# A change to a kernel

A Trainium2 kernel in raw Bass for eight cores. Each change is traced through the code before it is run; then its result is given, and at the end why.

## The inputs

From the reference program:

~~~python
kernel_name = 'mk_adj_preln_d2_adj_r2_b9fc50'
~~~

The reference program's inputs, by name, type and shape, before any split over the cores:

~~~text
x: float32 [8, 1024, 128]
adj: float32 [8, 1024, 1024]
L0_gnn_fc_w: float32 [128, 1024]
L0_gnn_fc_b: float32 [1024]
L0_gnn_q_w: float32 [128, 1]
L0_gnn_q_b: float32 [1]
L0_gnn_k_w: float32 [128, 1]
L0_gnn_k_b: float32 [1]
L0_gnn_fp_w: float32 [1024, 128]
L0_gnn_fp_b: float32 [128]
L1_gnn_w_se: float32 [3, 128]
L1_gnn_b_se: float32 [3]
L1_gnn_conv1_w: float32 [128, 128, 1]
L1_gnn_bn1_g: float32 [128]
L1_gnn_bn1_b: float32 [128]
L1_gnn_bn1_m: float32 [128]
L1_gnn_bn1_v: float32 [128]
L1_gnn_conv2_w: float32 [128, 128, 17]
L1_gnn_bn2_g: float32 [128]
L1_gnn_bn2_b: float32 [128]
L1_gnn_bn2_m: float32 [128]
L1_gnn_bn2_v: float32 [128]
L1_gnn_w_msg: float32 [128, 128]
L1_gnn_b_msg: float32 [128]
L1_gnn_w_ih: float32 [384, 256]
L1_gnn_b_ih: float32 [384]
L1_gnn_w_hh: float32 [384, 128]
L1_gnn_b_hh: float32 [384]
~~~

## The kernel

This version passes the check below. Parts that the changes do not touch are left out, as marked.

~~~python
import math
from contextlib import ExitStack
import numpy as np
import concourse.bass as bass
from concourse import mybir
F32 = mybir.dt.float32
F32R = mybir.dt.float32r
ALU = mybir.AluOpType
ACT = mybir.ActivationFunctionType
AX = mybir.AxisListType
CORES = 8
P = 128
N, D, H, S = 1024, 128, 8, 3
T = N // P
HALF = N // 2
QUARTER = N // 4
W = D + 1
# ... lines 18 to 28 left out
RING = 16
R_ROWS = 2
PARTS = ((0, 5), (5, T))
FIRST_PARTS = ((0, T // 2), (T // 2, T))
JOBS = [(0, *part) for part in FIRST_PARTS] + [(h, 0, T) for h in range(1, H - 2)] + [(h, *part) for part in PARTS for h in (H - 2, H - 1)]
JOB_OF_HEAD = [[job[0] for job in JOBS].index(h) for h in range(H)]
JOBS_DONE = (len(JOBS) - 2, len(JOBS))
ROWS_PROD, ROWS_SQ_N, ROWS_SQ_M = (0, 4), (32, 2), (64, 2)
FEATURES = 96
# ... lines 38 to 47 stand in the diff
for _name, _cols in (("kq_w", 2), ("ident", P), ("fcb", H), ("qk_b", 2), ("bn", 8), ("b_gate", 6), ("b_dist", 2),
                     ("dist_scale", 2), ("minus_lo", 2), ("fp_b", D), ("b_msg", D)):
# ... lines 50 to 59 left out
def build(nc, x, adj_t_in, fc_t_in, fp_in, vecs_in, late_in, raw_in, out, r_dram):
    with ExitStack() as ctx:
        def sb(name, shape, dt=F32):
            return ctx.enter_context(nc.sbuf_tensor(name, shape, dt))
        def sem(name):
            return ctx.enter_context(nc.semaphore(name))
        with nc.sbuf_tensor("ring", [P, RING, N], F32) as ring, nc.sbuf_tensor("adj_t", [P, T, N], F32) as adj_t, \
                nc.sbuf_tensor("x_in", [P, T, D], F32) as x_in, nc.sbuf_tensor("h0", [P, T, D], F32) as h0:
# ... lines 68 to 73 left out
        msg_lo = sb("msg_lo", [P, T, D], F32R)
        msg_hi = sb("msg_hi", [P, T, D], F32R)
        h0_t = sb("h0_t", [P, N])
        x_conv_hi = sb("x_conv_hi", [P, N], F32R)
        with nc.sbuf_tensor("y", [P, T, D], F32) as y:
            pass
        pair_hi, pair_lo = sb("pair_hi", [P, PLANE], F32R), sb("pair_lo", [P, PLANE], F32R)
        with nc.sbuf_tensor("values0", [P, T, W], F32) as values0, nc.sbuf_tensor("values1", [P, T, W], F32) as values1:
            pass
        values = [values0, values1]
        h1_hi, h1_lo = sb("h1_hi", [P, T * W], F32R), sb("h1_lo", [P, T * W], F32R)
        with nc.sbuf_tensor("values2", [P, T, W], F32) as values2:
# ... lines 86 to 88 left out
        with nc.sbuf_tensor("r_row0", [P, N], F32) as r_row0:
            pass
        feat = sb("feat", [P, P, T], F32R)
        with nc.sbuf_tensor("r_row1", [P, N], F32) as r_row1:
            pass
# ... lines 94 to 100 stand in the diff
        p_col = sb("p_col", [P, T, H])
        v_col = sb("v_col", [P, T, H])
# ... lines 103 to 108 left out
        w_kq, w_val = w_all[:, 0:KQ], w_all[:, KQ:].rearrange("p (h d) -> p h d", h=2)
        kq_sum_rep = sb("kq_sum_rep", [P, P])
# ... lines 111 to 117 stand in the diff
        ones = sb("ones", [P, P])
        minus_half = sb("minus_half", [P, T])
# ... lines 120 to 122 left out
        with nc.sbuf_tensor("fc_t", [P, H, D], F32) as fc_t, nc.sbuf_tensor("fp", [P, H, D], F32) as fp:
# ... lines 124 to 129 left out
        w_ih_lo = sb("w_ih_lo", [P, 2, 3 * D], F32R)
        conv_hi = sb("conv_hi", [P, 2, PLANE], F32R)
# ... lines 132 to 137 stand in the diff
        layer1 = sb("layer1", [P, 3, N])
        x1 = layer1[:, 0, :].rearrange("p (t d) -> p t d", t=T)
        h1 = layer1[:, 1, :].rearrange("p (t d) -> p t d", t=T)
        h1_t = layer1[:, 2, :]
        raw = layer1[:, :, :].rearrange("p k n -> p (k n)")[:, 0:RAW_COLS]
        taps_raw, ih_raw = raw[:, 0:TAPS * D], raw[:, TAPS * D:RAW_COLS]
        kern = [ring[:, m, :] for m in range(T)]
        msg_dist = ring[:, 12:14, :].rearrange("p k n -> p (k n)")[:, 0:T * MSG_COLS].rearrange("p (t c) -> p t c", t=T)
        msg, coords = msg_dist[:, :, 0:D], msg_dist[:, :, D:MSG_COLS].rearrange("p t c -> p c t")
# ... lines 147 to 150 left out
        feat_l, feat_r = feat[:, 0:4 * S + 4, :], feat[:, SIDE:SIDE + 4 * S + 4, :]
        kern_hi = [kern_hi_tiles[:, m, :] for m in range(T)]
# ... lines 153 to 159 stand in the diff
        step, kept = ring[:, 0, :], ring[:, 1, :]
        out_t = ring[:, 2, :]
# ... lines 162 to 171 left out
        def vec(name):
            return vecs[:, VEC[name][0]:VEC[name][1]]
        ident, bn = vec("ident"), vec("bn").rearrange("p (l v) -> p l v", l=2)
        b_gate_in = vec("b_gate").rearrange("p (s g) -> p s g", s=2)
        b_dist, dist_scale, minus_lo = vec("b_dist"), vec("dist_scale"), vec("minus_lo")
        w_msg, conv1_w, w_dist, w_hh = (late[:, a:b] for a, b in (LATE["w_msg"], LATE["conv1"], LATE["w_dist"],
                                                                 LATE["w_hh"]))
        banks = ctx.enter_context(nc.psum_tensor("banks", [P, 8, HALF], F32))
# ... lines 180 to 182 left out
        slot_b = bank_pair(6)
        r0_ps = [banks[:, 2, :], banks[:, 5, :]]
        w_kq_ps, bias_ps = banks[:, 5, :].rearrange("p (h c) -> p h c", h=H), banks[:, 4, 0:H]
        w_first_ps = banks[:, 0, 0:2 * D]
        kt_ps, km_ps = banks[0:H, 0, 2 * P:3 * P], banks[:, 0, 3 * P:3 * P + H]
# ... lines 188 to 193 stand in the diff
        msg_banks = [banks[:, b, 0:3 * MSG_COLS].rearrange("p (k c) -> p k c", k=3) for b in (6, 7, 2)]
        sums_ps = [banks[:, b, :].rearrange("p (e i) -> p e i", e=2) for b in (3, 6)]
        odd_ps = [banks[:, b, 0:WIDE] for b in (0, 7)]
        dist_ps = [bank_pair(1), bank_pair(4)]
# ... lines 198 to 205 stand in the diff
            return o_ps[j % 2][:, i // 3, (i % 3) * W:(i % 3 + 1) * W]
        x_loaded = [sem(f"x_loaded{i}") for i in range(2)]
        vecs_loaded = [sem(f"vecs_loaded{i}") for i in range(2)]
# ... lines 209 to 212 left out
        kq_sum_rep_ready, fp_acc_ready = sem("kq_sum_rep_ready"), sem("fp_acc_ready")
        ln_shift_ready = sem("ln_shift_ready")
        w_product, bout_product = sem("w_product"), sem("bout_product")
# ... lines 216 to 234 left out
        tile_filled, tile_used = sem("tile_filled"), sem("tile_used")
        rden_ready, head_added, y_ready = sem("rden_ready"), sem("head_added"), sem("y_ready")
        x_half_ready, y_tanh_ready, x1_ready = sem("x_half_ready"), sem("y_tanh_ready"), sem("x1_ready")
        h1_turned, h1_t_ready = sem("h1_turned"), sem("h1_t_ready")
        h1_biased_ready = sem("h1_biased_ready")
        x1_blocks_ready, x1_t_loaded = sem("x1_blocks_ready"), sem("x1_t_loaded")
        w_msg_dist_ready, b_diag_ready, b_coord_product = sem("w_msg_dist_ready"), sem("b_diag_ready"), sem("b_coord_product")
        b_msg_dist_ready, feat_clear = sem("b_msg_dist_ready"), sem("feat_clear")
        squares_ready, sq_ready, feat_hi_ready, feat_ready = sem("squares_ready"), sem("sq_ready"), sem("feat_hi_ready"), sem("feat_ready")
        feat_turned, dist_ready = sem("feat_turned"), sem("dist_ready")
        conv1_product, conv_raw_ready = sem("conv1_product"), sem("conv_raw_ready")
        conv_filled, conv_hi_ready, conv_lo_ready = sem("conv_filled"), sem("conv_hi_ready"), sem("conv_lo_ready")
        msg_product, msg_added, msg_ready = sem("msg_product"), sem("msg_added"), sem("msg_ready")
        dist_product, kern_ready, masked_ready = sem("dist_product"), sem("kern_ready"), sem("masked_ready")
        msg_hi_ready, msg_split = sem("msg_hi_ready"), sem("msg_split")
        kern_hi_ready, kern_split = sem("kern_hi_ready"), sem("kern_split")
# ... lines 251 to 256 left out
        h1_hi_ready, h1_split = sem("h1_hi_ready"), sem("h1_split")
        w_hh_hi_ready, w_hh_split = sem("w_hh_hi_ready"), sem("w_hh_split")
        gate_h_product, gate_r_product = sem("gate_h_product"), sem("gate_r_product")
        gate_z_product, gate_n_product = sem("gate_z_product"), sem("gate_n_product")
        gh_ready, r_ready, rgh_ready = sem("gh_ready"), sem("r_ready"), sem("rgh_ready")
# ... lines 262 to 268 stand in the diff
            return buf[:, i * HALF:(i + 1) * HALF]
        def tile_slot(j, t):
            return (T * j + t) % RING
        def token_columns(part):
            return slice(PARTS[part][0] * P, PARTS[part][1] * P)
        def pieces(part):
            a, b = PARTS[part][0] * P, PARTS[part][1] * P
# ... lines 276 to 282 stand in the diff
            return T * 2 * (h // 2) + T * (t // (T // 2)) + 2 * (t % (T // 2)) + h % 2 + 1
        blk = ctx.enter_context(nc.Block())
        def load_x(eng, part):
            span = slice(*LN_PARTS[0][part])
            eng.dma_start(x_in[:, span, :], x[:, span, :]).then_inc(x_loaded[part], 16)
        @blk.sync
        def _(sp):
            load_x(sp, 0)
            sp.dma_start(vecs[:, 0:VEC_FIRST], vecs_in[:, 0:VEC_FIRST]).then_inc(vecs_loaded[0], 16)
            for i in range(2):
                sp.dma_start(half(fc_t.rearrange("p h i -> p (h i)"), i), half(fc_t_in, i)).then_inc(fc_loaded[i], 16)
            sp.dma_start(fp.rearrange("p h d -> p (h d)"), fp_in).then_inc(fp_loaded, 16)
            sp.dma_start(vecs[:, VEC_FIRST:], vecs_in[:, VEC_FIRST:]).then_inc(vecs_loaded[1], 16)
            for i in range(T // 2):
                sp.dma_start(adj_t[:, 2 * i:2 * i + 2, :], adj_t_in[:, 2 * i:2 * i + 2, :]).then_inc(adj_loaded[i], 16)
            sp.wait_ge(r_stored, 16)
            for h in range(1, H):
                if h >= R_ROWS:
                    sp.wait_ge(tile_filled, T * JOB_OF_HEAD[h - R_ROWS + 1])
                sp.dma_start(r_row[h % R_ROWS][:, :], r_dram[h:h + 1, :].to_broadcast([P, N]))\
                  .then_inc(r_loaded[h % R_ROWS], 16)
# ... lines 304 to 316 stand in the diff
            for i in range(len(gate_z_pieces)):
                sp.wait_ge(out_stored[i], 16)
        @blk.gpsimd
        def _(pool):
            pool.memset(ones[:, :], 1.0).then_inc(consts_ready, 1)
            pool.memset(minus_half[:, :], -0.5).then_inc(consts_ready, 1)
            def rstd(layer, part):
                s, span = ln[layer], slice(*LN_PARTS[layer][part])
                pool.wait_ge(s["s_mv"], part + 1)
                pool.tensor_scalar(s["var"][:, span], s["mv"][:, span, 1], EPS, None, ALU.add).then_inc(s["s_var"], 1)
# ... lines 327 to 348 left out
        def _(pe):
# ... lines 350 to 382 left out
            def pair_values(k):
# ... lines 384 to 386 left out
                cols = slice(k // 2 * 2 * D, (k // 2 + 1) * 2 * D)
# ... lines 388 to 421 left out
            pe.transpose(kt_ps, k_part[:, :], ident).then_inc(k_part_turned, 1)
            other_value_weights(6, H)
            pe.wait_ge(k_diag_ready, 1)
            pe.matmul(km_ps, ones[0:H, :], k_diag[:, :], start=True, stop=True).then_inc(k_max_spread, 1)
# ... lines 426 to 431 left out
            def turn_query_rows():
                pe.wait_ge(r_col_ready, 1)
                pe.wait_ge(values_ready, T)
# ... lines 435 to 447 stand in the diff
                    pe.wait_ge(values_ready, T * H)
                a, b = PARTS[part]
                for t in range(a, b):
                    last = pe.transpose(block(h1_turn_ps[part], t - a), h1[:, t, :], ident)
                last.then_inc(h1_turned, 1)
            def attend(j, side):
                h, first, end = JOBS[j]
# ... lines 455 to 482 left out
            def messages(part):
                pe.wait_ge(h1_t_ready, part + 1)
                for a, b, g in MSG_GROUPS[part]:
                    for t in range(a, b):
                        last = pe.matmul(msg_banks[g][:, t - a, :], block(h1_t, t), w_msg_dist[:, :], start=True, stop=True)
                    last.then_inc(msg_product, 1)
            def first_conv(part):
                if part == 1:
                    pe.wait_ge(conv_hi_ready, 1)
                project(conv1_ps, conv1_w, part, P, conv1_product)
            def turn_features(part):
                pe.wait_ge(feat_clear, 3)
                pe.wait_ge(feat_ready, part + 1)
                a, b = PARTS[part]
                for t in range(a, b):
                    last = pe.transpose(block(turned_ps[part], t - a), feat.bitcast(F32)[:, :, t], ident)
                last.then_inc(feat_turned, 1)
            def convolve(i, side):
                at, odd_at = i * QUARTER, (-1, QUARTER - 2)[i]
                even, mixed, odd = sums_ps[i][:, 0, :], sums_ps[i][:, 1, :], odd_ps[i]
                def product(n, ps, w, v, first=False):
                    for work in side.get(n, ()):
                        work()
                    return pe.matmul(ps, w, v, start=first, stop=False, skip_group_check=True)
                n = 0
                for j in range(EVEN_TAPS):
                    for w in (conv2_hi, conv2_lo):
                        product(n, even, w[:, 2 * j, :], conv_hi[:, 0, at + j:at + j + QUARTER], n == 0)
                        n += 1
                for j in range(1, ODD_TAPS + 1):
                    for w in (conv2_hi, conv2_lo):
                        product(n, odd, w[:, 2 * j - 1, :], conv_hi[:, 1, odd_at + j:odd_at + j + WIDE], n == 2 * EVEN_TAPS)
                        n += 1
                pe.wait_ge(conv_lo_ready, i + 1)
                for j in range(EVEN_TAPS):
                    product(n, even, conv2_hi[:, 2 * j, :], conv_lo[:, 0, at + j:at + j + QUARTER])
                    n += 1
                for j in range(1, ODD_TAPS + 1):
                    product(n, odd, conv2_hi[:, 2 * j - 1, :], conv_lo[:, 1, odd_at + j:odd_at + j + WIDE])
                    n += 1
                pe.wait_ge(pads_ready, 2)
                pe.wait_ge(tap_sum_split, 1)
                pe.wait_ge(pair_hi_ready, i + 1)
                for j in range(EVEN_TAPS):
                    for hi in (True, False):
                        w = (conv2_hi if hi else conv2_lo)[:, 0, :] if j == 0 else (tap_sum_hi if hi else tap_sum_lo)[:, j - 1, :]
                        product(n, mixed, w, pair_hi[:, at + j:at + j + QUARTER])
                        n += 1
                pe.wait_ge(pair_split, i + 1)
                for j in range(EVEN_TAPS):
                    w = conv2_hi[:, 0, :] if j == 0 else tap_sum_hi[:, j - 1, :]
                    last = product(n, mixed, w, pair_lo[:, at + j:at + j + QUARTER])
                    n += 1
                last.then_inc(conv2_product, 1)
            def distances(m):
                if m == 0:
                    pe.wait_ge(dist_ready, 4)
                elif m == 1:
                    pe.wait_ge(conv_hi_ready, 2)
                else:
                    pe.wait_ge(kern_ready, m - 1)
                for i in range(2):
                    last = pe.matmul(half(dist_ps[m % 2], i), block(dist_l, m), half(dist_r, i), start=True, stop=True)
                last.then_inc(dist_product, 1)
            def pass_messages(m):
# ... lines 548 to 559 stand in the diff
                                         stop=(m == T - 1 and n == len(terms) - 1), skip_group_check=True)
                if m == T - 1:
# ... lines 562 to 584 left out
            pe.wait_ge(h1_t_ready, 1)
            pe.wait_ge(head_added, JOBS_DONE[0])
            first_conv(0)
            messages(0)
            pe.wait_ge(conv_filled, 1)
# ... lines 590 to 606 stand in the diff
            gate(gate_n_ps, from_in(2, 0), from_in(2, 1), gate_n_product, by_halves=True)
            for i, (cols, slot) in enumerate(gate_z_pieces):
                if i == 2:
                    pe.wait_ge(gh_ready, 1)
                terms = hidden(1) + from_in(1, 0) + from_in(1, 1)
# ... lines 612 to 615 left out
        def _(act):
            def copy(dst, src):
                return act.activation(dst, src, ACT.Copy)
# ... lines 619 to 673 left out
            for k in range(-1, H - 2):
                if k >= 0:
                    scale_pair(k)
                else:
# ... lines 678 to 681 left out
                    copy(w_val_hi, w_rest).then_inc(w_val_hi_ready, 1)
                if k == 2:
                    act.wait_ge(bout_product, 1)
                    copy(b_msg_dist[:, D:MSG_COLS], b_coord_ps).then_inc(b_msg_dist_ready, 1)
                    copy(b_out[:, :], bout_ps).then_inc(b_out_ready, 1)
                    act.wait_ge(raw_loaded, 16)
                    copy(conv2_hi[:, :, :].rearrange("p k o -> p (k o)"), taps_raw).then_inc(split_hi_ready, 1)
                elif k == 3:
                    copy(w_ih_hi[:, :, :].rearrange("p i n -> p (i n)"), ih_raw).then_inc(split_hi_ready, 1)
                    act.wait_ge(late_loaded, 16)
                    copy(w_hh_hi[:, :], w_hh).then_inc(w_hh_hi_ready, 1)
            def tanh_y(part):
                act.wait_ge(head_added, JOBS_DONE[part])
                span = slice(*PARTS[part])
                act.activation(y_tanh[:, span, :], y[:, span, :], ACT.Tanh, scale=0.5).then_inc(y_tanh_ready, 1)
# ... lines 697 to 702 stand in the diff
                                      conv1_ps[:, cols].rearrange("p (i e) -> p e i", e=2), ACT.Relu,
                                      bias=bn_aff[:, 0, 1:2], scale=bn_aff[:, 0, 0:1])
# ... lines 705 to 710 left out
            def split_pairs_hi(part):
                a, b = token_columns(part).start // 2, token_columns(part).stop // 2
                act.wait_ge(pair_ready, part + 1)
                copy(pair_hi[:, EDGE + a:EDGE + b], pair_raw[:, a:b]).then_inc(pair_hi_ready, 1)
            def copy_features(part):
# ... lines 716 to 723 stand in the diff
            copy(tap_sum_hi[:, :, :], tap_sum).then_inc(tap_sum_hi_ready, 1)
            act.wait_ge(tile_filled, T * len(JOBS))
            act.activation(feat[:, :, :], ones[:, None, 0:T].to_broadcast([P, P, T]), ACT.Copy, scale=0.0).then_inc(feat_clear, 1)
            act.wait_ge(feat_clear, 1)
            act.activation(feat_l[:, Q_HI - 2:Q_HI, :], ones[:, None, 0:T].to_broadcast([P, 2, T]), ACT.Copy, scale=-0.5)
            act.activation(feat_r[:, Q_HI:Q_LO + 1, :], ones[:, None, 0:T].to_broadcast([P, 2, T]), ACT.Copy, scale=-0.5)\
# ... lines 730 to 735 stand in the diff
            conv_input_raw(0)
            for buf in (pair_hi, pair_lo):
                for at in (0, PLANE - EDGE):
                    last = act.activation(buf[:, at:at + EDGE], ones[:, 0:EDGE], ACT.Copy, scale=0.0)
# ... lines 740 to 755 stand in the diff
            def conv_hi_part(i):
                act.wait_ge(conv2_added, i + 1)
# ... lines 758 to 772 stand in the diff
            act.wait_ge(gate_h_product, 1)
            act.activation(gh_half[:, :], gate_h_ps, ACT.Identity, bias=b_gate[:, 2:3], scale=0.5).then_inc(gh_ready, 1)
# ... lines 775 to 782 left out
            for i, (cols, slot) in enumerate(gate_z_pieces):
                act.wait_ge(gate_z_product, i + 1)
                act.activation(z_gate[:, cols], slot, ACT.Tanh, bias=b_gate[:, 1:2], scale=0.5).then_inc(z_tanh_ready, 1)
        @blk.vector
        def _(dve):
# ... lines 788 to 835 left out
            dve.tensor_scalar(k_diag[:, :], ident[0:H, 0:H], k_max[:, 0:1], None, ALU.mult).then_inc(k_diag_ready, 1)
            dve.wait_ge(k_max_spread, 1)
            dve.wait_ge(b_sum_ready, 1)
            dve.tensor_tensor(q_shift[:, :], km_ps, b_sum[:, :], ALU.add).then_inc(q_shift_ready, 1)
            dve.wait_ge(q_shift_ready, 1)
            dve.tensor_tensor(r_col[:, :, :].rearrange("p h t -> p t h"), kq_sb[:, :, H:KQ],
                              q_shift[:, None, :].to_broadcast([P, T, H]), ALU.add).then_inc(q_shifted, 1)
            dve.wait_ge(q_shifted, 1)
            dve.tensor_scalar(r_col[:, :, :], r_col[:, :, :], 0.0, None, ALU.max).then_inc(q_ready, 1)
            dve.tensor_tensor(k_low[:, :, :], kq_sb[:, :, 0:H], km_ps[:, None, :].to_broadcast([P, T, H]), ALU.subtract)\
               .then_inc(k_low_ready, 1)
# ... lines 847 to 858 stand in the diff
                dve.tensor_tensor(y[:, :, :], y[:, :, :], b_out[:, None, :].to_broadcast([P, T, D]), ALU.add)\
                   .then_inc(y_ready, 1)
            def score_tiles(j):
                h, first, end = JOBS[j]
                cols = slice(first * P, end * P)
# ... lines 864 to 869 left out
                for t in range(T):
                    if j == 0 and t % 2 == 0:
                        dve.wait_ge(adj_loaded[t // 2], 16)
                    if T * j + t >= RING:
                        dve.wait_ge(tile_used, T * j + t + 1 - RING)
# ... lines 875 to 878 left out
            def add_head(j):
                h, first, end = JOBS[j]
# ... lines 881 to 899 left out
            def late_biases():
                dve.wait_ge(bn_step, 2)
                dve.tensor_tensor(bn_aff[:, :, 0], bn[:, :, 0], bn_tmp[:, :, 1], ALU.mult).then_inc(bn_step, 1)
                dve.wait_ge(bn_step, 3)
                dve.tensor_tensor(bn_tmp[:, :, 0], bn[:, :, 2], bn_aff[:, :, 0], ALU.mult).then_inc(bn_step, 1)
                dve.tensor_scalar(bn_minus[:, :], bn_aff[:, 1, 0:1], -1.0, None, ALU.mult)
                dve.wait_ge(bn_step, 4)
                dve.tensor_tensor(bn_aff[:, :, 1], bn[:, :, 1], bn_tmp[:, :, 0], ALU.subtract).then_inc(bias_ready, 1)
                dve.tensor_tensor(b_gate[:, 0:2], b_gate_in[:, 0, 0:2], b_gate_in[:, 1, 0:2], ALU.add)
# ... lines 909 to 915 stand in the diff
                dve.wait_ge(split_hi_ready, n + 1)
                dve.tensor_tensor(lo, whole, hi.bitcast(F32), ALU.subtract).then_inc(split_ready, 1)
            def first_output(part):
                span = slice(*PARTS[part])
                dve.wait_ge(y_tanh_ready, part + 1)
                dve.scalar_tensor_tensor(out=x1[:, span, :], in0=y_tanh[:, span, :], scalar=0.5,
                                         in1=x_in[:, span, :], op0=ALU.mult, op1=ALU.add).then_inc(x1_ready, 1)
                dve.wait_ge(x1_ready, part + 1)
                moments(1, x1, part)
            def split_conv_in(part):
                cols = slice(token_columns(part).start // 2, token_columns(part).stop // 2)
# ... lines 927 to 933 left out
            def split_pairs_lo(part):
                cols = slice(token_columns(part).start // 2, token_columns(part).stop // 2)
# ... lines 936 to 946 left out
            def messages(part):
                dve.wait_ge(b_msg_dist_ready, 2)
                for a, b, g in MSG_GROUPS[part]:
                    dve.wait_ge(msg_product, g + 1)
                    dve.tensor_tensor(msg_dist[:, a:b, :], msg_banks[g][:, 0:b - a, :],
                                      b_msg_dist[:, None, :].to_broadcast([P, b - a, MSG_COLS]), ALU.add).then_inc(msg_added, 1)
            def features(part):
# ... lines 954 to 978 left out
                dve.tensor_tensor(q_lo, sums, q_hi.bitcast(F32), ALU.subtract).then_inc(feat_ready, 1)
            def rectify_messages():
                dve.wait_ge(msg_added, 3)
                dve.tensor_scalar(msg, msg, 0.0, None, ALU.max).then_inc(msg_ready, 1)
            def mask_kernel(m):
                dve.wait_ge(kern_ready, m + 1)
                dve.tensor_tensor(kern[m], kern[m], adj_t[:, m, :], ALU.mult).then_inc(masked_ready, 1)
            def split_messages():
                dve.wait_ge(msg_hi_ready, 1)
                dve.wait_ge(x1_ready, 2)
                dve.tensor_tensor(msg_lo[:, :, :], msg, msg_hi[:, :, :].bitcast(F32), ALU.subtract).then_inc(msg_split, 1)
# ... lines 990 to 995 stand in the diff
                x_even, x_odd = (half(x_conv, i).rearrange("p (i e) -> p e i", e=2)[:, e, :] for e in range(2))
                part = conv_part
                dve.wait_ge(conv2_product, i + 1)
                if i == 1:
                    dve.wait_ge(conv2_added, 1)
                dve.wait_ge(h1_biased_ready, 1)
                dve.scalar_tensor_tensor(out=part, in0=sums_ps[i], scalar=scale, in1=h1_biased[:, i], op0=ALU.mult,
                                         op1=ALU.add).then_inc(conv_mixed, 1)
                dve.wait_ge(conv_mixed, 2 * i + 1)
                dve.scalar_tensor_tensor(out=part[:, 1, :], in0=sums_ps[i][:, 0, :], scalar=minus, in1=part[:, 1, :],
                                         op0=ALU.mult, op1=ALU.add).then_inc(conv_mixed, 1)
                dve.scalar_tensor_tensor(out=x_even, in0=odd[:, i:i + QUARTER], scalar=scale, in1=part[:, 0, :],
                                         op0=ALU.mult, op1=ALU.add)
                dve.wait_ge(conv_mixed, 2 * i + 2)
                dve.scalar_tensor_tensor(out=x_odd, in0=odd[:, i + 1:i + 1 + QUARTER], scalar=minus, in1=part[:, 1, :],
                                         op0=ALU.mult, op1=ALU.add).then_inc(conv2_added, 1)
            def conv_lo_part(i):
                dve.wait_ge(x_conv_hi_ready, i + 1)
                dve.scalar_tensor_tensor(out=half(x_conv_lo, i), in0=half(x_conv, i), scalar=0.0,
                                         in1=half(x_conv_hi, i).bitcast(F32), op0=ALU.max,
                                         op1=ALU.subtract).then_inc(x_conv_ready, 1)
# ... lines 1017 to 1025 left out
            for j in range(len(JOBS)):
# ... lines 1027 to 1038 left out
                elif j == JOB_OF_HEAD[2]:
                    dve.tensor_scalar(x_in[:, :, :], x_in[:, :, :], 0.5, None, ALU.add).then_inc(x_half_ready, 1)
# ... lines 1041 to 1047 left out
                elif j == JOB_OF_HEAD[5]:
                    sum_taps()
                    dve.wait_ge(w_hh_hi_ready, 1)
                    dve.tensor_tensor(w_hh_lo[:, :], w_hh, w_hh_hi[:, :].bitcast(F32), ALU.subtract).then_inc(w_hh_split, 1)
# ... lines 1052 to 1089 stand in the diff
                   .then_inc(nmp_ready, 1)
            dve.wait_ge(x1_t_loaded, X1_MOVES)
            dve.tensor_tensor(kept[:, :], h1_t[:, :], x1_t[:, :], ALU.add).then_inc(kept_ready, 1)
            dve.wait_ge(gh_ready, 1)
            for i in range(2):
                dve.wait_ge(r_ready, i + 1)
                dve.scalar_tensor_tensor(out=half(gh_half, i), in0=half(r_gate, i), scalar=1.0, in1=half(gh_half, i),
                                         op0=ALU.add, op1=ALU.mult).then_inc(rgh_ready, 1)
            for i in range(2):
                dve.wait_ge(gate_n_product, i + 1)
                dve.wait_ge(rgh_ready, i + 1)
                dve.tensor_tensor(half(r_gate, i), gate_n_ps[i], half(gh_half, i), ALU.add).then_inc(n_added, 1)
            for i in range(2):
                dve.wait_ge(n_ready, i + 1)
                dve.tensor_tensor(half(step, i), half(h1_t, i), half(r_gate, i), ALU.subtract).then_inc(step_ready, 1)
# ... lines 1105 to 1111 stand in the diff
                dve.scalar_tensor_tensor(out=out_t[:, cols], in0=out_t[:, cols], scalar=0.5, in1=kept[:, cols],
                                         op0=ALU.mult, op1=ALU.add).then_inc(out_ready, 1)
# ... lines 1114 to 1120 left out
def kernel(**inputs):
# ... lines 1122 to 1132 left out
    b_dist = np.zeros((FEATURES, 2), np.float32)
    for side, groups in enumerate(((ROWS_PROD, ROWS_SQ_M), (ROWS_PROD, ROWS_SQ_N))):
# ... lines 1135 to 1143 left out
    for side, groups in enumerate((((S, 3 * S), (64 + S, 64 + 2 * S)), ((2 * S, 4 * S), (32 + S, 32 + 2 * S)))):
# ... lines 1145 to 1150 left out
    vec_parts = dict(
        ident=np.eye(P, dtype=np.float32), k_rep=np.broadcast_to(l0("k_w"), (P, P)),
# ... lines 1153 to 1157 left out
        b_dist=b_dist, dist_scale=dist_scale, minus_lo=minus_lo, fp_b=rows(l0("fp_b")), b_msg=rows(l1("b_msg")))
# ... lines 1159 to 1163 left out
    shared = dict(
        fc_t=np.ascontiguousarray(l0("fc_w").reshape(D, H, D).transpose(2, 1, 0).reshape(P, H * D)),
        fp=np.ascontiguousarray(l0("fp_w").reshape(H, D, D).transpose(1, 0, 2).reshape(P, H * D)),
# ... lines 1167 to 1179 left out
~~~

## The check

Each version is built for the chip and then run in the instruction-level simulator with its race detector on. The run must end, and the outputs must be finite and agree with the reference within bounds. A version can fail by a data race, a semaphore race, a deadlock, NaN or inf, wrong values, a read of memory that it has not written, or a refusal by the build. The simulator fills memory that was never written with NaN and refuses most reads of bytes that still belong to an earlier tile. The race detector takes semaphore waits and drains, with what follows from them, as order. Queue order serves between TensorE's matmuls and transposes, except in the row-tile case below; on another engine it does not order a compute instruction's write after an earlier compute instruction's read, whatever the distance. It also counts as data races, when nothing orders them, two engines on one PSUM bank and 32-partition quadrant, reads included; two matmuls from different row tiles of one tiling mode into one bank and quadrant; and two Pool instructions in which different Q7 cores both read or both write the same 16 partitions, the cores being counted from each operand's start partition. A wait on an engine's compute instruction covers its earlier compute instructions. Most reads of SBUF or PSUM bytes last written under another tensor's name are refused, padding included.

## Change 1, to the kernel above

~~~diff
--- before.py
+++ after.py
@@ -38,10 +38,8 @@
 Q_HI, Q_LO = 4 * S + 2, 4 * S + 3
 SIDE = 32
 BLOCK = 32
-X1_MOVES = 16 * (P // BLOCK) ** 2
+X1_MOVES = 2 * 16 * (P // BLOCK) ** 2
 MSG_COLS = D + S
-FULL_TILES = (6, 7)
-SPLIT_TILES = T - len(FULL_TILES)
 MSG_GROUPS = (((0, 3, 0), (3, 5, 1)), ((5, 8, 2),))
 VEC = {}
 _at = 0
@@ -94,7 +92,6 @@
         dist_r = sb("dist_r", [P, N], F32R)
         r_row = [r_row0, r_row1]
         w_msg_dist, b_msg_dist = sb("w_msg_dist", [P, MSG_COLS]), sb("b_msg_dist", [P, MSG_COLS])
-        b_dist_diag = sb("b_dist_diag", [P, S])
         kq_sb = sb("kq_sb", [P, T, 2 * H])
         k_low = sb("k_low", [P, T, H])
         r_col = sb("r_col", [P, H, T])
@@ -111,7 +108,8 @@
         b_sum = sb("b_sum", [P, H])
         qk_b_sum = sb("qk_b_sum", [P, 1])
         q_shift = sb("q_shift", [P, H])
-        fp_acc = sb("fp_acc", [P, D])
+        b_cols = sb("b_cols", [P, MSG_COLS])
+        fp_acc, b_dist_diag = b_cols[:, 0:D], b_cols[:, D:MSG_COLS]
         b_out = sb("b_out", [P, D])
         vecs = sb("vecs", [P, VEC_COLS])
         late = sb("late", [P, LATE_COLS])
@@ -132,6 +130,8 @@
         conv_lo = sb("conv_lo", [P, 2, PLANE], F32R)
         bn_minus = sb("bn_minus", [P, 1])
         nmp_hi, nmp_lo = dist_l, dist_r
+        with nc.sbuf_tensor("x1_blocks", [P, N], F32) as x1_blocks:
+            pass
         x_conv_lo = sb("x_conv_lo", [P, N], F32R)
         h0_hi, h0_lo = (buf.rearrange("p e i -> p (e i)")[:, 0:N] for buf in (conv_hi, conv_lo))
         w_val_hi, w_val_lo = x_conv_hi[:, 0:(H - 2) * D], x_conv_lo[:, 0:(H - 2) * D]
@@ -153,7 +153,6 @@
         kern_lo = [kern_lo_tiles[:, m, :] for m in range(T)]
         conv_raw = ring[:, 9, :].rearrange("p (e i) -> p e i", e=2)
         h1_biased, x1_t = ring[:, 10, :].rearrange("p (f e i) -> p f e i", f=2, e=2), ring[:, 11, :]
-        x1_blocks = ring[:, T - 1, :]
         x_conv, pair_raw = ring[:, 14, :], ring[:, 14, HALF:N]
         conv_part = ring[:, 13, QUARTER:QUARTER + HALF].rearrange("p (e i) -> p e i", e=2)
         r_gate, gh_half, z_gate = ring[:, 12, :], ring[:, 13, :], ring[:, 15, :]
@@ -188,6 +187,7 @@
         kqv_ps = banks[:, 3:6, 0:3 * (KQ + D)].rearrange("p b (k c) -> p b k c", k=3)
         rt_ps = banks[0:H * T, 3, 0:P]
         w_rest_ps, bout_ps = [banks[:, 6, :], banks[:, 1, 0:2 * D]], slot_b[:, (H - 2) * D:(H - 1) * D]
+        b_cols_ps = slot_b[:, (H - 2) * D:(H - 2) * D + MSG_COLS]
         b_coord_ps = slot_b[:, (H - 1) * D:(H - 1) * D + S]
         h1_turn_ps = [banks[:, 6:8, :].rearrange("p c n -> p (c n)")[:, 0:5 * P], banks[:, 2, 0:3 * P]]
         conv1_ps, turned_ps = bank_pair(4), [bank_pair(6), banks[:, 1, :]]
@@ -198,8 +198,7 @@
         nmp_ps = [banks[:, 3, :], banks[:, 0, :]]
         gate_h_ps, gate_r_ps = bank_pair(1), bank_pair(4)
         gate_n_ps = [banks[:, 0, :], banks[:, 3, :]]
-        gate_z_pieces = [(slice(0, HALF), banks[:, 6, :]), (slice(HALF, HALF + QUARTER), banks[:, 7, 0:QUARTER]),
-                         (slice(HALF + QUARTER, N), banks[:, 1, 0:QUARTER])]
+        gate_z_pieces = [(slice(i * QUARTER, (i + 1) * QUARTER), banks[:, b, 0:QUARTER]) for i, b in enumerate((6, 7, 1, 2))]
         def first_values(t):
             return kqv_ps[:, t // 3, t % 3, KQ:]
         def o_block(j, i):
@@ -262,7 +261,7 @@
         z_tanh_ready, kept_ready = sem("z_tanh_ready"), sem("kept_ready")
         n_added, n_ready, step_ready = sem("n_added"), sem("n_ready"), sem("step_ready")
         step_scaled, out_ready = sem("step_scaled"), sem("out_ready")
-        out_stored = [sem(f"out_stored{i}") for i in range(3)]
+        out_stored = [sem(f"out_stored{i}") for i in range(4)]
         def block(buf, t):
             return buf[:, t * P:(t + 1) * P]
         def half(buf, i):
@@ -276,7 +275,8 @@
             cuts = [a] + [c for c in (HALF,) if a < c < b] + [b]
             return [slice(c, d) for c, d in zip(cuts, cuts[1:])]
         LN_PARTS = (((0, 4), (4, T)), PARTS)
-        DIST_STEPS = (2, 8, 20, 31, 44, 60, 76)
+        EARLY_DIST_STEPS, DIST_STEPS = (65, 70), (2, 10, 24, 36, 52)
+        DIST_AHEAD = len(EARLY_DIST_STEPS) + len(DIST_STEPS)
         def values_done(h, t):
             if h < 2:
                 return T * h + t + 1
@@ -304,13 +304,16 @@
                 if h == R_ROWS - 1:
                     sp.dma_start(raw, raw_in).then_inc(raw_loaded, 16)
                     sp.dma_start(late[:, :], late_in).then_inc(late_loaded, 16)
-            sp.wait_ge(x1_blocks_ready, 1)
-            for q in range(P // BLOCK):
-                for b in range(P // BLOCK):
-                    src = x1_blocks[q * BLOCK:(q + 1) * BLOCK, :].rearrange("p (t d) -> p t d", t=T)
-                    dst = x1_t[b * BLOCK:(b + 1) * BLOCK, :].rearrange("p (t n) -> p t n", t=T)
-                    sp.dma_start(dst[:, :, q * BLOCK:(q + 1) * BLOCK], src[:, :, b * BLOCK:(b + 1) * BLOCK])\
-                      .then_inc(x1_t_loaded, 16)
+            for part, (first, end) in enumerate(PARTS):
+                sp.wait_ge(x1_blocks_ready, part + 1)
+                if part == 0:
+                    sp.wait_ge(tile_used, T * (len(JOBS) - 1))
+                for q in range(P // BLOCK):
+                    for b in range(P // BLOCK):
+                        src = x1_blocks[q * BLOCK:(q + 1) * BLOCK, :].rearrange("p (t d) -> p t d", t=T)
+                        dst = x1_t[b * BLOCK:(b + 1) * BLOCK, :].rearrange("p (t n) -> p t n", t=T)
+                        sp.dma_start(dst[:, first:end, q * BLOCK:(q + 1) * BLOCK],
+                                     src[:, first:end, b * BLOCK:(b + 1) * BLOCK]).then_inc(x1_t_loaded, 16)
             for i, (cols, _) in enumerate(gate_z_pieces):
                 sp.wait_ge(out_ready, i + 1)
                 sp.dma_start(out[:, cols], out_t[:, cols]).then_inc(out_stored[i], 16)
@@ -435,13 +438,10 @@
                 pe.matmul(rt_ps, r_col[:, :, :].rearrange("p h t -> p (h t)"), ident, start=True, stop=True)\
                   .then_inc(r_turned, 1)
             def output_bias():
-                pe.wait_ge(fp_acc_ready, H)
-                pe.wait_ge(vecs_loaded[1], 16)
+                pe.wait_ge(fp_acc_ready, H + 1)
+                pe.wait_ge(b_diag_ready, 1)
                 pe.wait_ge(values_ready, T * 5)
-                pe.matmul(bout_ps, ones[:, :], fp_acc[:, :], start=True, stop=False)
-                pe.matmul(bout_ps, ident, vec("fp_b"), start=False, stop=True)
-                pe.wait_ge(b_diag_ready, 1)
-                pe.matmul(b_coord_ps, ones[:, :], b_dist_diag[:, :], start=True, stop=True).then_inc(bout_product, 1)
+                pe.matmul(b_cols_ps, ones[:, :], b_cols[:, :], start=True, stop=True).then_inc(bout_product, 1)
             def turn_h1(part):
                 pe.wait_ge(ln[1]["s_out"], part + 1)
                 if part == 0:
@@ -548,12 +548,8 @@
                 if m == 0:
                     pe.wait_ge(msg_split, 1)
                     pe.wait_ge(conv2_added, 1)
-                if m in FULL_TILES:
-                    pe.wait_ge(masked_ready, m + 1)
-                    terms = ((msg, kern),)
-                else:
-                    pe.wait_ge(kern_split, m + 1)
-                    terms = ((msg_hi, kern_hi), (msg_lo, kern_hi), (msg_hi, kern_lo))
+                pe.wait_ge(kern_split, m + 1)
+                terms = ((msg_hi, kern_hi), (msg_lo, kern_hi), (msg_hi, kern_lo))
                 for i in range(2):
                     for n, (sent, tiles) in enumerate(terms):
                         last = pe.matmul(nmp_ps[i], sent[:, m, :], half(tiles[m], i), start=(m == 0 and n == 0),
@@ -590,17 +586,19 @@
             pe.wait_ge(split_ready, 2)
             pe.wait_ge(pads_ready, 1)
             pe.wait_ge(head_added, JOBS_DONE[1])
-            convolve(0, {46: [lambda: turn_h1(1)], 51: [lambda: turn_features(0)], 57: [lambda: messages(1)],
-                         60: [lambda: first_conv(1)], 76: [lambda: turn_features(1)]})
+            side = {40: [lambda: turn_h1(1)], 47: [lambda: messages(1)], 49: [lambda: turn_features(0)],
+                    51: [lambda: first_conv(1)], 54: [lambda: turn_features(1)]}
+            side |= {n: [lambda m=m: distances(m)] for m, n in enumerate(EARLY_DIST_STEPS)}
+            convolve(0, side)
             pe.wait_ge(conv_filled, 2)
-            convolve(1, {n: [lambda m=m: distances(m)] for m, n in enumerate(DIST_STEPS)})
+            convolve(1, {n: [lambda m=m: distances(m)] for m, n in enumerate(DIST_STEPS, len(EARLY_DIST_STEPS))})
             for m in range(T):
                 pass_messages(m)
-                if m < T - len(DIST_STEPS):
-                    distances(m + len(DIST_STEPS))
+                if m < T - DIST_AHEAD:
+                    distances(m + DIST_AHEAD)
             pe.wait_ge(kern_ready, T)
             pe.wait_ge(w_hh_split, 1)
-            pe.wait_ge(h1_split, 1)
+            pe.wait_ge(h1_split, 2)
             gate(halves(gate_h_ps), hidden(2), [], gate_h_product)
             pe.wait_ge(x_conv_ready, 2)
             gate(halves(gate_r_ps), hidden(0) + from_in(0, 0), from_in(0, 1), gate_r_product, by_halves=True)
@@ -697,6 +695,10 @@
             def copy_h1_t(part):
                 act.wait_ge(h1_turned, part + 1)
                 act.activation(h1_t[:, token_columns(part)], h1_turn_ps[part], ACT.Relu).then_inc(h1_t_ready, 1)
+            def split_h1_hi(part):
+                cols = token_columns(part)
+                act.wait_ge(h1_t_ready, part + 1)
+                copy(h1_hi[:, cols], h1_t[:, cols]).then_inc(h1_hi_ready, 1)
             def conv_input(part, buf, at):
                 cols = token_columns(part)
                 return act.activation(buf[:, :, at + cols.start // 2:at + cols.stop // 2],
@@ -716,8 +718,11 @@
                 cols = token_columns(part)
                 act.wait_ge(feat_turned, part + 1)
                 turned = turned_ps[part][:, 0:cols.stop - cols.start]
+                if part == 1:
+                    act.wait_ge(dist_ready, 3)
                 copy(dist_l[:, cols], turned).then_inc(dist_ready, 1)
-                copy(dist_r[0:SIDE, cols], turned[SIDE:2 * SIDE, :]).then_inc(dist_ready, 1)
+                if part == 0:
+                    copy(dist_r[0:SIDE, cols], turned[SIDE:2 * SIDE, :]).then_inc(dist_ready, 1)
             tanh_y(0)
             act.wait_ge(tap_sum_ready, 1)
             act.wait_ge(tile_used, T * (len(JOBS) - 1))
@@ -730,6 +735,7 @@
                .then_inc(feat_clear, 1)
             act.activation(dist_r[:, :], ones[:, None, :].to_broadcast([P, T, P]), ACT.Copy, scale=0.0).then_inc(feat_clear, 1)
             copy_h1_t(0)
+            split_h1_hi(0)
             act.wait_ge(bias_ready, 2)
             conv_input_hi(0)
             tanh_y(1)
@@ -740,16 +746,13 @@
             last.then_inc(pads_ready, 1)
             split_pairs_hi(0)
             copy_h1_t(1)
-            act.wait_ge(h1_t_ready, 2)
+            split_h1_hi(1)
             act.activation(h1_biased[:, :, :, :], h1_t.rearrange("p (f i e) -> p f e i", f=2, e=2), ACT.Identity,
                            bias=bn_aff[:, 1, 1:2]).then_inc(h1_biased_ready, 1)
             copy_features(0)
             conv_input_hi(1)
+            copy_features(1)
             conv_input_raw(1)
-            copy_features(1)
-            split_pairs_hi(1)
-            act.wait_ge(msg_ready, 1)
-            copy(msg_hi[:, :, :], msg).then_inc(msg_hi_ready, 1)
             def split_kernel_hi(m):
                 act.wait_ge(masked_ready, m + 1)
                 copy(kern_hi[m], kern[m]).then_inc(kern_hi_ready, 1)
@@ -758,15 +761,18 @@
                 act.activation(half(x_conv_hi, i), half(x_conv, i), ACT.Relu).then_inc(x_conv_hi_ready, 1)
             for m in range(T):
                 act.wait_ge(dist_product, m + 1)
-                if m == T - 1:
-                    act.wait_ge(x1_t_loaded, X1_MOVES)
                 act.activation(kern[m], dist_ps[m % 2], ACT.Exp, scale=2.0).then_inc(kern_ready, 1)
-                if 0 < m <= SPLIT_TILES:
+                if m == 0:
+                    split_pairs_hi(1)
+                else:
                     split_kernel_hi(m - 1)
-                if m == 3:
+                if m == 2:
+                    act.wait_ge(msg_ready, 1)
+                    copy(msg_hi[:, :, :], msg).then_inc(msg_hi_ready, 1)
+                if m == 4:
                     conv_hi_part(0)
+            split_kernel_hi(T - 1)
             conv_hi_part(1)
-            copy(h1_hi[:, 0:N], h1_t[:, :]).then_inc(h1_hi_ready, 1)
             act.wait_ge(nmp_product, 1)
             for i in range(2):
                 copy(half(nmp_hi, i), nmp_ps[i]).then_inc(nmp_hi_ready, 1)
@@ -847,12 +853,11 @@
             def sum_output_bias():
                 for h in range(H):
                     if h == 0:
-                        dve.tensor_scalar(fp_acc[:, :], fp[:, 0, :], vec("fcb")[:, 0:1], None, ALU.mult)\
-                           .then_inc(fp_acc_ready, 1)
-                        continue
-                    dve.wait_ge(fp_acc_ready, h)
-                    dve.scalar_tensor_tensor(out=fp_acc[:, :], in0=fp[:, h, :], scalar=vec("fcb")[:, h:h + 1],
-                                             in1=fp_acc[:, :], op0=ALU.mult, op1=ALU.add).then_inc(fp_acc_ready, 1)
+                        dve.wait_ge(vecs_loaded[1], 16)
+                        dve.tensor_scalar(fp_acc, vec("fp_b"), 1.0 / P, None, ALU.mult).then_inc(fp_acc_ready, 1)
+                    dve.wait_ge(fp_acc_ready, h + 1)
+                    dve.scalar_tensor_tensor(out=fp_acc, in0=fp[:, h, :], scalar=vec("fcb")[:, h:h + 1], in1=fp_acc,
+                                             op0=ALU.mult, op1=ALU.add).then_inc(fp_acc_ready, 1)
             def add_output_bias():
                 dve.wait_ge(b_out_ready, 1)
                 dve.wait_ge(head_added, JOB_OF_HEAD[5])
@@ -909,7 +914,7 @@
                 dve.tensor_copy(b_gate[:, 2:3], b_gate_in[:, 1, 2:3]).then_inc(bn_step, 1)
                 dve.wait_ge(bn_step, 5)
                 dve.tensor_scalar(b_gate[:, :], b_gate[:, :], 0.5, None, ALU.mult).then_inc(bias_ready, 1)
-                dve.tensor_scalar(b_dist_diag[:, :], ident[:, 0:S], b_dist[:, 1:2], None, ALU.mult).then_inc(b_diag_ready, 1)
+                dve.tensor_scalar(b_dist_diag, ident[:, 0:S], b_dist[:, 1:2], None, ALU.mult).then_inc(b_diag_ready, 1)
                 dve.wait_ge(vecs_loaded[1], 16)
                 dve.tensor_copy(b_msg_dist[:, 0:D], vec("b_msg")).then_inc(b_msg_dist_ready, 1)
             def split_lo(n, lo, whole, hi):
@@ -990,6 +995,18 @@
             def split_kernel_lo(m):
                 dve.wait_ge(kern_hi_ready, m + 1)
                 dve.tensor_tensor(kern_lo[m], kern[m], kern_hi[m].bitcast(F32), ALU.subtract).then_inc(kern_split, 1)
+            def split_h1_lo(part):
+                cols = token_columns(part)
+                dve.wait_ge(h1_hi_ready, part + 1)
+                dve.tensor_tensor(h1_lo[:, cols], h1_t[:, cols], h1_hi[:, cols].bitcast(F32), ALU.subtract).then_inc(h1_split, 1)
+            def turn_x1(part):
+                cols = token_columns(part)
+                dve.wait_ge(x1_ready, part + 1)
+                dve.transpose(x1_blocks[:, cols], layer1[:, 0, cols]).then_inc(x1_blocks_ready, 1)
+            def copy_last_features():
+                cols = token_columns(1)
+                dve.wait_ge(feat_turned, 2)
+                dve.tensor_copy(dist_r[0:SIDE, cols], turned_ps[1][SIDE:2 * SIDE, 0:cols.stop - cols.start]).then_inc(dist_ready, 1)
             def conv_add(i):
                 scale, minus = bn_aff[:, 1, 0:1], bn_minus[:, 0:1]
                 odd = odd_ps[i]
@@ -1052,38 +1069,40 @@
                 elif j == JOBS_DONE[0] - 1:
                     dve.wait_ge(x_half_ready, 1)
                     first_output(0)
+                    turn_x1(0)
                     normalise(1, x1, h1, 0)
                 elif j == JOBS_DONE[0]:
                     split_tap_sums()
+            split_h1_lo(0)
             first_output(1)
             split_conv_in(0)
             messages(0)
             normalise(1, x1, h1, 1)
             split_pairs_lo(0)
             features(0)
-            dve.wait_ge(x1_ready, 2)
-            dve.transpose(x1_blocks, layer1[:, 0, :]).then_inc(x1_blocks_ready, 1)
+            split_h1_lo(1)
             messages(1)
             features(1)
+            rectify_messages()
+            copy_last_features()
+            turn_x1(1)
             split_conv_in(1)
-            rectify_messages()
+            mask_kernel(0)
             split_pairs_lo(1)
-            mask_kernel(0)
-            split_messages()
             mask_kernel(1)
             split_kernel_lo(0)
+            mask_kernel(2)
+            split_kernel_lo(1)
             conv_add(0)
-            for m in range(2, T):
+            split_messages()
+            for m in range(3, T):
                 mask_kernel(m)
-                if m - 1 < SPLIT_TILES:
-                    split_kernel_lo(m - 1)
-                if m == 3:
-                    conv_lo_part(0)
-                if m == 6:
-                    conv_add(1)
+                split_kernel_lo(m - 1)
+            split_kernel_lo(T - 1)
+            conv_add(1)
+            dve.wait_ge(x1_t_loaded, X1_MOVES)
+            conv_lo_part(0)
             conv_lo_part(1)
-            dve.wait_ge(h1_hi_ready, 1)
-            dve.tensor_tensor(h1_lo[:, 0:N], h1_t[:, :], h1_hi[:, 0:N].bitcast(F32), ALU.subtract).then_inc(h1_split, 1)
             for i in range(2):
                 dve.wait_ge(nmp_hi_ready, i + 1)
                 dve.tensor_tensor(half(nmp_lo, i), nmp_ps[i], half(nmp_hi, i).bitcast(F32), ALU.subtract)\
@@ -1105,7 +1124,7 @@
             dve.wait_ge(kept_ready, 1)
             for i, (cols, _) in enumerate(gate_z_pieces):
                 dve.wait_ge(z_tanh_ready, i + 1)
-                dve.wait_ge(step_ready, 1 if i == 0 else 2)
+                dve.wait_ge(step_ready, 1 + i // 2)
                 dve.scalar_tensor_tensor(out=out_t[:, cols], in0=z_gate[:, cols], scalar=1.0, in1=step[:, cols],
                                          op0=ALU.subtract, op1=ALU.mult).then_inc(step_scaled, 1)
                 dve.wait_ge(step_scaled, i + 1)
~~~

### Trace

1. Hunks in order.
   - `X1_MOVES` becomes 2·16·16 = 512, and the `FULL_TILES` constants go.
   - `fp_acc` and `b_dist_diag` become views of a new `b_cols` [P, 131].
   - `x1_blocks` leaves ring slot 7 for a tensor whose bytes `x_conv_lo` then takes.
   - `b_cols_ps` is new, the z gate has four pieces in banks 6, 7, 1, 2, and `out_stored` has four entries.
   - Distances 0 and 1 move into `convolve(0)` at n = 65 and 70.
   - SP moves x1 in two parts.
   - `output_bias` is one matmul.
   - All eight kernel tiles are split.
   - The h1 split goes by parts and earlier.
   - `copy_features(1)` shares its work with DVE and precedes `conv_input_raw(1)`.
   - The ACT and DVE tails are reordered.

2. Bias sum. `dve.tensor_scalar(fp_acc, vec("fp_b"), 1.0 / P, ...)` raises `fp_acc_ready` to 1. Trip h=0 waits 1 and raises 2; h=3 waits 4 and raises 5; h=7 waits 8 and raises 9. PE waits H + 1 = 9. The ones matmul sums 128 rows of fp_b/128, which gives fp_b back. Columns 768 to 898 of `slot_b` lie in bank 7 (512 to 1023), so one bank holds the output. `b_coord_ps` starts at 896 = 768 + 128, which agrees. `b_diag_ready` covers the last three columns. Correct.

3. Does `x1_blocks` overwrite live bytes? Its bytes hold `w_val_lo`, a view of `x_conv_lo`. `turn_x1(0)` follows `first_output(0)`, which waits `y_tanh_ready` 1, which ACT raises after `head_added` 9. JOBS has 2 + 5 + 4 = 11 entries; job 8 is head 7, tiles 0 to 4. Its sum over all source tiles needs every value product, so the weight reads are finished. At the other end, `dve.wait_ge(x1_t_loaded, X1_MOVES)` stands before both `conv_lo_part` calls. Each part is 16 DMAs of 16, 256 per part and 512 in all, so the wait means every source read is done. PE reads `x_conv_lo` only after `x_conv_ready` 2.

4. Does the early DMA into `x1_t`, ring slot 11, hit a live tile? Tiles of slot 11 are 11, 27, 43, 59, 75. SP waits `tile_used` 80, beyond 76. Job 10 holds tiles 80 to 87, slots 0 to 7. Part 0 moves t = 0..4, part 1 t = 5..7; the two transposes have 640 and 384 columns, multiples of 32. Scratch views in the left-out lines cannot be checked. The removed ACT wait at m = 7 protected ring slot 7, which no longer holds `x1_blocks`.

5. `h1_hi` and `h1_lo` sit on the bytes of `values0` and `values1`, and both are now written earlier. ACT has passed `act.wait_ge(tile_used, T * (len(JOBS) - 1))` = 80 before `split_h1_hi(0)`, so PE has finished jobs 0 to 9, head 6 included. Job 10 reads head 7. The head-to-buffer map is left out. `split_h1_lo(0)` stands after the DVE job loop, where the last head's sum belongs. The printed lines show no conflict. PE then waits `h1_split` 2, which two DVE increments reach.

6. Feature split over two engines. `turned_ps[1]` is bank 1. DVE reads it after `feat_turned` 2 and raises `dist_ready`. ACT waits 3 before its own read: two of its increments plus DVE's one, and the fourth comes only after that wait, so 3 has a single meaning. Hence no two readers share the bank. DVE's write to `dist_r` follows ACT's clearing through `feat_clear` 3, PE and `feat_turned`. The PSUM read of partitions 32 to 63 into SBUF partitions 0 to 31 has one PSUM input, which the Trainium skill's PSUM page allows on VectorE.

7. `distances(0)` at n=65 writes banks 1 and 2 after `dist_ready` 4. That covers both bank 1 reads, and DVE's `messages(1)` read of bank 2, which is earlier in DVE's queue than its increment. Closed.

8. `distances(1)` at n=70 writes banks 4 and 5, where `conv1_ps` lay. Formerly `conv_input_raw(1)` preceded `copy_features(1)`, so `dist_ready` 4 covered that read as well; now it comes after. Only `pe.wait_ge(conv_hi_ready, 2)` is left. The two increments are in left-out lines. PE's wait for the conv_hi data is `conv_filled`, which suggests that `conv_hi_ready` belongs to the later raw pass, and `first_conv(1)` uses it as the release of the same banks. If it belongs to the hi pass, this is a race on bank 5. The point stays open and is the main risk.

9. Deadlock walk through `convolve(0)`. n=40 needs `normalise` part 1, which follows `split_h1_lo(0)`. That needs ACT's `split_h1_hi(0)`, after PE's earlier `turn_h1(0)`. n=47 needs `copy_h1_t(1)`, fed by n=40. n=49 needs `features(0)`. DVE's `split_h1_lo(1)` needs n=40 only. n=54 needs `features(1)`, after `messages(1)`, fed by n=47. `copy_last_features` needs n=54, and ACT's `copy_features(1)` follows that. n=65 then goes. No cycle.

10. `convolve(1)`: m=2 at n=2 needs `kern_ready` 1; m=3 at 10 needs 2; m=6 at 52 needs 5. ACT trip 0 needs `pair_ready` 2, from the inputs of `split_conv_in(1)`, which DVE does before any mask. Trip 2 copies `msg_hi` after `msg_ready`. Trip 4 waits `conv2_added` 1, and DVE's `conv_add(0)` stands before `split_messages`, needing only `conv2_product` 1. `distances(7)` follows `pass_messages(0)` and needs `kern_ready` 6, from trip 5, fed by m=5 at n=36. Trip 7 then feeds `mask_kernel(7)`, `split_kernel_hi(7)` and `split_kernel_lo(7)`. `conv_add(1)` needs `conv2_product` 2, already passed. All run.

11. Is DVE's write of `x_conv` half 1 over `pair_raw` ordered after its own read? PE waits `pair_split` 2 before `conv2_product` 2, and DVE waits that product. Closed. `pass_messages(0)` writes banks 3 and 0 after `conv2_added` 1, once DVE has read them.

12. Four z pieces. Banks 6 and 7 were read by `conv_add(1)`, covered by `x_conv_ready` 2. Banks 1 and 2 held `gate_h_ps`; `if i == 2: pe.wait_ge(gh_ready, 1)` covers both pieces. `step_ready` 1 + i // 2 gives 1, 1, 2, 2 for columns from 0, 256, 512, 768. `out_stored` has four entries for four stores.

13. Weighing. Counts, banks and the tail order hold. The riskiest new access is `distances(1)` into banks 4 and 5, closed by `pe.wait_ge(conv_hi_ready, 2)` if that increment follows the raw pass. A pass is forecast; failing that, a PSUM race there would be the first fault.

Verdict before the run: it passes the check (chance of passing: 66 in 100).

### Result

The version passed the check. It also gave the right result on a Trainium2 chip.

## Why change 1 passed

A near version failed with a data race:

~~~text
PsumBankConflict: PSUM bank conflict (core 0): Activation READ(banks) and the earlier DVE READ(banks) both use PSUM bank 1, partitions 32-63, and nothing orders them: the earlier instruction is DVE instruction #291 and engine Activation is only synchronized with DVE instructions through #289.
Prior Instruction I-2146 : DVE TensorCopy wait:S[feat_turned]>=2 out=[dt.float32r@dist_r_set+640:[[1024, 32], [1, 384]]] in=[dt.float32@banks_set+131584:[[4096, 32], [1, 384]]]  update:S[dist_ready]++1
[cut]
~~~

From that version to this one (the hunks that bear on the fault; 9 others are left out):

~~~diff
--- before.py
+++ after.py
@@ -720,4 +719,6 @@
                 act.wait_ge(feat_turned, part + 1)
                 turned = turned_ps[part][:, 0:cols.stop - cols.start]
+                if part == 1:
+                    act.wait_ge(dist_ready, 3)
                 copy(dist_l[:, cols], turned).then_inc(dist_ready, 1)
                 if part == 0:
~~~

One place where this change can break is PSUM bank 1 after the second feature turn. `turned_ps[1]` now has two readers on two engines, and both are released by `feat_turned` 2. DVE's `copy_last_features` reads partitions 32 to 63, and ACT's `copy(dist_l[:, cols], turned)` reads all partitions of the same bank.

In this version ACT first runs `act.wait_ge(dist_ready, 3)`. ACT's part 0 supplies two increments. ACT's next one comes only after the wait, so the third can only be DVE's, attached to its completed copy. The two reads cannot overlap.

The near version lacked that wait, and its run stopped with "Activation READ(banks) and the earlier DVE READ(banks) both use PSUM bank 1, partitions 32-63". The DVE side is named: the TensorCopy I-2146 into `dist_r_set+640`, 384 columns. The ACT instruction is cut from the printed message, but the added wait stands directly before ACT's `dist_l` copy of part 1, which reads that bank after the same `feat_turned` 2.

The deciding rule is in the Trainium skill's PSUM page and in the check: two engines on one bank and quadrant must be ordered, reads against reads included. Before the change both part 1 copies ran on ACT's own queue, so one engine alone read the bank.

The trace in hindsight. The deciding step is 6: it names bank 1, the two readers, and why `dist_ready` 3 can only mean DVE's increment.

One small error is in step 10, where `conv_add(0)` is said to be "needing only `conv2_product` 1". It also waits for `h1_biased_ready` 1, which ACT raises before `copy_features(0)`, so the deadlock walk still holds.

Step 8 rested on left-out lines for the increments of `conv_hi_ready`. The pass settles that in the checked run ACT's reads of banks 4 and 5 are ordered before `distances(1)`. Step 5 did not have the head-to-buffer map; the pass shows no conflict there, not the map itself.

To carry over. When a change gives one of two reads of a PSUM bank and quadrant to another engine, check that one reader waits on an increment which can come only after the other reader's instruction has completed, because the producer's semaphore releases both at once.
